# Edge-message graph layer with gated update, layer norm and multi-head attention

A Trainium2 kernel in raw Bass, and a series of changes to it. Each change is traced through the code, then its result is given.

The kernel turns the adjacency matrix into at most 1152 edge slots, held as nine chunks of 128 in three batches, and takes a dense path when `flag` is 0. The Vector engine builds one-hot matrices and index columns, TensorE selects and aggregates through PSUM, ScalarE counts and evacuates, and the Pool queue gathers rows of `edge_table` and of `x` by indirect DMA. Source features `xg` come from one-hot matmuls over three bf16 parts of `x` for the first `CPE` chunks, and from DMA for the rest. A gated update with layer norm then feeds graph attention, a residual and a second layer norm. Each engine runs its own instruction stream, and only explicit semaphore counts order the streams; on the Vector engine `link` and `slink` wait for the engine's own completions.

## The inputs

The reference program's inputs, by name, type and shape:

~~~text
x: float32 [512, 128]
adj: int32 [512, 512]
L0_gnn_edge_table: float32 [262144, 128]
L0_gnn_w_ih: float32 [384, 128]
L0_gnn_w_hh: float32 [384, 128]
L0_gnn_b_ih: float32 [384]
L0_gnn_b_hh: float32 [384]
L1_gnn_W: float32 [4, 128, 32]
L1_gnn_a: float32 [4, 64, 1]
~~~

## The kernel

This version passes the check below. Parts that the changes do not touch are left out, as marked.

~~~python
from contextlib import ExitStack
import concourse.bass as bass
from concourse import mybir
F32 = mybir.dt.float32
F16 = mybir.dt.float16
BF16 = mybir.dt.bfloat16
U32 = mybir.dt.uint32
I32 = mybir.dt.int32
ALU = mybir.AluOpType
ACT = mybir.ActivationFunctionType
P = 128
EPS = 1e-5
SLOPE = 0.2
NEG = -1e30
POS_MAX = 2040.0
AX = mybir.AxisListType.X
def build_gnn(nc, x, adj, edge_table, w_ih, w_hh, b_ih, b_hh, w_gat, a_gat, out):
    N, H = x.shape
    Q = N // P
    NH, _, D = w_gat.shape
    G = 4
    NBUF = 2
    NC = 9
    B = 3
    CPE = 5
    NB = NC // B
    S = NC * P
    BROWS = 96
    BS = B * P
    NGROUP = N // G
    AHEAD = 2
    assert H == P and NH * D == H and Q == 4
    with ExitStack() as ctx:
        def sb(name, shape, dt=F32):
            return ctx.enter_context(nc.sbuf_tensor(name, shape, dt))
        def ps(name, shape, dt=F32):
            return ctx.enter_context(nc.psum_tensor(name, shape, dt))
        def sem(name):
            return ctx.enter_context(nc.semaphore(name))
        x_sb = sb("x_sb", [P, Q, H])
        x_half = sb("x_half", [P, Q, H])
        x_il = sb("x_il", [P, Q, H])
        adj_i = sb("adj_i", [P, Q, N], I32)
        wih_sb = sb("wih_sb", [P, 3, H])
        whh_sb = sb("whh_sb", [P, 3, H])
        bias4 = sb("bias4", [BROWS, 4, H])
        bias_hh = sb("bias_hh", [BROWS, 2, H])
        bias_lo = sb("bias_lo", [BROWS, 4, H])
        bias_mid = sb("bias_mid", [BROWS, 4, H], BF16)
        bias3 = sb("bias3", [BROWS, 4, H], BF16)
        wcat = sb("wcat", [P, H + 2 * NH])
        a_col = sb("a_col", [P, 2])
        ident = sb("ident", [P, P])
        headmask = sb("headmask", [P, NH])
        adj_f_all = sb("adj_f", [P, Q, N])
# ... lines 56 to 151 left out
        vmax = sb("vmax", [P, NH])
        m1 = sb("m1", [P, NH])
        nmax = sb("nmax", [P, NH])
        e_sb = T_buf[:].rearrange("p b g f -> p (b g f)")[:, NH * N:2 * NH * N].rearrange("p (n j) -> p n j", n=NH)
        p_sb = prod[:].rearrange("p b g f -> p (b g f)")[:, 0:NH * N].rearrange("p (n j) -> p n j", n=NH)
        rsum = sb("rsum", [P, NH])
        rinv = sb("rinv", [P, NH])
        pT = prod[:].rearrange("p b g f -> p (b g f)")[:, NH * N:2 * NH * N].rearrange("p (n q i) -> p n q i", n=NH, q=Q)
        hp = g_t2
        out_sb = g_n
        ps_gate = [ps(f"ps_gate{k}", [P, Q, H]) for k in range(4)]
        ps_v = ps_gate
        ps_t = [ps(f"ps_t{k}", [P, 4, P]) for k in range(2)]
        ps_a = ps("ps_a", [P, Q, P])
        ps_b = ps("ps_b", [P, 512])
        sel_bank = [ps_t[k][:].rearrange("p q i -> p (q i)") for k in range(2)]
        xg_bank = [ps_a[:].rearrange("p q i -> p (q i)"), sel_bank[0]]
        rrow_bank = sel_bank + [xg_bank[0]]
        proj_bank = [t.rearrange("p q f -> p (q f)")[:, 0:2 * (H + 2 * NH)].rearrange("p (q f) -> p q f", q=2)
                     for t in (ps_a[:], ps_gate[1][:])]
        agg_bank = ps_b[:]
        z_bank = ps_gate[0][:].rearrange("p q h -> p (q h)")
        mean_bank = ps_b[0:1, 0:H]
        zT_bank = [ps_b[:], ps_a[:].rearrange("p q i -> p (q i)"), ps_gate[1][:].rearrange("p q h -> p (q h)")]
        hg_bank = [ps_gate[2][:].rearrange("p q h -> p (q h)"), ps_gate[3][:].rearrange("p q h -> p (q h)"),
                   ps_gate[1][:].rearrange("p q h -> p (q h)")]
        num_bank = [ps_t[k][:].rearrange("p q i -> p (q i)")[:, 0:2 * (H + NH)].rearrange("p (q f) -> p q f", q=2)
                    for k in range(2)]
        row_bank = ps_gate[3][:].rearrange("p q h -> p (q h)")
        ps_ab = [ps_a[:].rearrange("p q i -> p (q i)"), ps_b[:]]
        s_x = sem("s_x"); s_xi = sem("s_xi"); s_adj = [sem(f"s_adj{q}") for q in range(Q)]; s_w = sem("s_w"); s_bias = sem("s_bias"); s_ac = sem("s_ac")
        s_T = [sem(f"s_T{b}") for b in range(NBUF)]
        s_const = sem("s_const"); s_bz = sem("s_bz"); s_bsum = sem("s_bsum"); s_bhi = sem("s_bhi"); s_bres = sem("s_bres"); s_bmid = sem("s_bmid"); s_bias3 = sem("s_bias3"); s_abd = sem("s_abd")
        s_wide = sem("s_wide"); s_wa = sem("s_wa"); s_wacp = sem("s_wacp")
        s_adjf = sem("s_adjf"); s_neg = sem("s_neg")
        s_tp = sem("s_tp"); s_tc = sem("s_tc")
        s_prod = sem("s_prod"); s_acol = sem("s_acol"); s_agg = sem("s_agg"); s_aggc = sem("s_aggc")
        s_gate = sem("s_gate"); s_rz = sem("s_rz"); s_dv = sem("s_dv"); s_nn = sem("s_nn"); s_npre = sem("s_npre")
        s_var = sem("s_var"); s_rstd = sem("s_rstd"); s_x1 = sem("s_x1")
        s_h = sem("s_h"); s_hc = sem("s_hc"); s_v = sem("s_v")
        s_e = sem("s_e"); s_p = sem("s_p"); s_pt = sem("s_pt"); s_ptc = sem("s_ptc"); s_att = sem("s_att")
        s_slot = sem("s_slot"); s_whh = sem("s_whh"); s_sidx = sem("s_sidx"); s_xs = [sem(f"s_xs{c}") for c in range(NC)]; s_h3 = sem("s_h3"); s_hres = sem("s_hres"); s_hnc = sem("s_hnc"); s_basec = sem("s_basec"); s_adjTp = sem("s_adjTp"); s_adjT = sem("s_adjT"); s_x1T = sem("s_x1T"); s_uc = sem("s_uc"); s_ri = sem("s_ri"); s_iota = sem("s_iota"); s_c16 = sem("s_c16"); s_x3 = sem("s_x3"); s_scan = sem("s_scan"); s_sq = sem("s_sq")
        s_sum = sem("s_sum"); s_base = sem("s_base"); s_tot = sem("s_tot"); s_flag = sem("s_flag"); s_pos = sem("s_pos")
        s_hn = sem("s_hn"); s_row = sem("s_row"); s_sel = sem("s_sel"); s_cnt = sem("s_cnt"); s_idx = sem("s_idx")
        s_cast = sem("s_cast"); s_jr = sem("s_jr"); s_jrc = sem("s_jrc"); s_col = sem("s_col"); s_c32 = sem("s_c32")
        s_rr = sem("s_rr"); s_rrc = sem("s_rrc"); s_xg = sem("s_xg"); s_xgc = sem("s_xgc")
        s_edge = [sem(f"s_edge{c}") for c in range(NC)]
        s_ep = sem("s_ep"); s_rT = sem("s_rT"); s_aggs = sem("s_aggs"); s_aggT = sem("s_aggT")
        s_emp = sem("s_emp"); s_er = sem("s_er"); s_erc = sem("s_erc"); s_new = sem("s_new")
        s_uv3 = sem("s_uv3"); s_z = sem("s_z"); s_zs = sem("s_zs"); s_zT = sem("s_zT"); s_zm = sem("s_zm"); s_mT = sem("s_mT")
        s_hg = sem("s_hg"); s_mean = sem("s_mean"); s_meanc = sem("s_meanc"); s_ze = sem("s_ze"); s_pe = sem("s_pe")
        s_vals = sem("s_vals"); s_num = sem("s_num"); s_ds = sem("s_ds"); s_dd = sem("s_dd"); s_pl = sem("s_pl")
        s_il = sem("s_il"); s_rnum = sem("s_rnum"); s_v3 = sem("s_v3"); s_vhi = sem("s_vhi"); s_vres = sem("s_vres"); s_vmid = sem("s_vmid"); s_o = sem("s_o"); s_out = sem("s_out")
        x_v = x.rearrange("(p q) h -> p q h", q=Q)
        out_v = out.rearrange("(t p) h -> p t h", p=P)
        adj_v = adj.rearrange("(p q) j -> p q j", q=Q)
        T_v = edge_table.rearrange("(i p q) h -> i p (q h)", p=P, q=Q)
        block = ctx.enter_context(nc.Block())
        def batch(b):
            return slice(b * BS, (b + 1) * BS)
        @block.sync
        def _(sp):
            for q in range(Q):
                sp.dma_start(adj_i[:, q], adj_v[:, q]).then_inc(s_adj[q], 16)
            sp.dma_start(x_sb[:], x.rearrange("(t p) h -> p t h", p=P)).then_inc(s_x, 16)
            sp.dma_start(whh_sb[:], w_hh.rearrange("(g p) h -> p g h", p=P)).then_inc(s_whh, 16)
            sp.dma_start(wih_sb[:], w_ih.rearrange("(g p) h -> p g h", p=P)).then_inc(s_w, 16)
            sp.dma_start(wcat[:, 0:H].rearrange("p (n d) -> p n d", n=NH), w_gat.rearrange("n p d -> p n d"))\
                .then_inc(s_w, 16)
            sp.dma_start(x_il[:], x_v).then_inc(s_xi, 16)
            with nc.allow_non_contiguous_dma(reason="256 attention weights"):
                for n in range(NH):
                    sp.dma_start(a_col[n * D:(n + 1) * D, :],
                                 a_gat[n, :, 0].rearrange("(k d) -> d k", k=2)).then_inc(s_ac, 16)
            sp.wait_ge(s_flag, 1)
            sparse = sp.value_load(flag[0:1, 0:1], min_val=0, max_val=1)
            with sp.If(sparse == 0):
                for b in range(NBUF):
                    sp.dma_start(T_buf[:, b], T_v[b * G:(b + 1) * G].rearrange("i p f -> p i f")).then_inc(s_T[b], 16)
                with sp.Fori(0, NGROUP // NBUF - 1) as it:
                    for b in range(NBUF):
                        sp.wait_ge(s_prod, it * NBUF + b + 1)
                        src = T_v[bass.ds((it * NBUF + b + NBUF) * G, G)].rearrange("i p f -> p i f")
                        sp.dma_start(T_buf[:, b], src).then_inc(s_T[b], 16)
            for k in range(2):
                sp.wait_ge(s_o, 2 * k + 2)
                sp.dma_start(out_v[:, 2 * k:2 * k + 2], out_sb[:, 2 * k:2 * k + 2]).then_inc(s_out, 16)
            sp.wait_ge(s_out, 32)
        @block.gpsimd
        def _(pool):
            nc.gpsimd.memset(ident[:], 0.0).then_inc(s_const, 1)
            nc.gpsimd.memset(headmask[:], 1.0).then_inc(s_const, 1)
            nc.gpsimd.memset(upper16[:], 0.0).then_inc(s_const, 1)
            nc.gpsimd.iota(iota_s[:], [[1, S]], base=0, channel_multiplier=0,
                           allow_small_or_imprecise_dtypes=True).then_inc(s_iota, 1)
            nc.gpsimd.iota(node_id[:], [[1, Q]], base=0, channel_multiplier=Q,
                           allow_small_or_imprecise_dtypes=True).then_inc(s_iota, 1)
            nc.gpsimd.iota(slot_id[:], [[P, NC]], base=0, channel_multiplier=1,
                           allow_small_or_imprecise_dtypes=True).then_inc(s_iota, 1)
            pool.wait_ge(s_const, 3)
            nc.gpsimd.affine_select(out=ident[:], in_=ident[:], compare_op=ALU.not_equal, fill=1.0, base=0,
                                    pattern=[[-1, P]], channel_multiplier=1).then_inc(s_const, 1)
            nc.gpsimd.affine_select(out=headmask[:], in_=headmask[:], compare_op=ALU.is_ge, fill=0.0, base=0,
                                    pattern=[[-D, NH]], channel_multiplier=1).then_inc(s_const, 1)
            nc.gpsimd.affine_select(out=upper16[:], in_=upper16[:], compare_op=ALU.is_ge, fill=1.0, base=0,
                                    pattern=[[-1, P]], channel_multiplier=1).then_inc(s_const, 1)
            pool.wait_ge(s_const, 6)
            nc.gpsimd.affine_select(out=headmask[:], in_=headmask[:], compare_op=ALU.is_ge, fill=0.0, base=D - 1,
                                    pattern=[[D, NH]], channel_multiplier=-1).then_inc(s_const, 1)
            pool.wait_ge(s_bias, 48)
            nc.gpsimd.tensor_tensor(bias4[:, 0:2], bias4[:, 0:2], bias_hh[:], ALU.add).then_inc(s_bsum, 1)
            pool.wait_ge(s_bhi, 1)
            nc.gpsimd.tensor_tensor(bias_lo[:], bias4[:], bias3[:], ALU.subtract).then_inc(s_bres, 1)
            pool.wait_ge(s_bres, 1)
            pool.wait_ge(s_xi, 16)
            nc.gpsimd.tensor_copy(x3[:, 0], x_il[:]).then_inc(s_x3, 1)
            pool.wait_ge(s_x3, 1)
            pool.wait_ge(s_bmid, 2)
            nc.gpsimd.tensor_tensor(bias3[64:96], bias_lo[64:96], bias_mid[64:96], ALU.subtract).then_inc(s_bias3, 1)
            pool.wait_ge(s_bias3, 1)
            nc.gpsimd.tensor_tensor(xres[:], x_il[:], x3[:, 0], ALU.subtract).then_inc(s_x3, 1)
            pool.wait_ge(s_x3, 2)
            nc.gpsimd.tensor_copy(x3[:, 1], xres[:]).then_inc(s_x3, 1)
            pool.wait_ge(s_x3, 3)
            nc.gpsimd.tensor_tensor(x3[:, 2], xres[:], x3[:, 1], ALU.subtract).then_inc(s_x3, 1)
            for b in range(NB):
                pool.wait_ge(s_idx, b + 1)
                for c in range(b * B, (b + 1) * B):
                    nc.gpsimd.indirect_dma_start(
                        out=edge[:, c], out_offset=None, in_=edge_table,
                        in_offset=bass.IndirectOffsetOnAxis(ap=eidx[:, c:c + 1], axis=0)).then_inc(s_edge[c], 16)
                if (b + 1) * B > CPE:
                    pool.wait_ge(s_sidx, b - CPE // B + 1)
                    for c in range(max(b * B, CPE), (b + 1) * B):
                        nc.gpsimd.indirect_dma_start(
                            out=xg[:, c], out_offset=None, in_=x,
                            in_offset=bass.IndirectOffsetOnAxis(ap=sidx[:, c:c + 1], axis=0)).then_inc(s_xs[c], 16)
            pool.wait_ge(s_flag, 1)
            sparse = pool.value_load(flag[0:1, 0:1], min_val=0, max_val=1)
            with pool.If(sparse == 0):
# ... lines 292 to 324 left out
            def count(b):
                for c in range(b * B, (b + 1) * B):
                    act.wait_ge(s_sel, c + 1)
                    nc.scalar.activation(sgn[:, c % 2, 0:N - 1], sel_bank[c % 2][:, 0:N - 1], ACT.Sign, scale=-1.0,
                                         bias=slot_half[:, c:c + 1], accum_out=cnt[:, c:c + 1])
                    nc.scalar.copy(row1[:, c:c + 1], sel_bank[c % 2][:, N - 1:N]).then_inc(s_cnt, 1)
            def keep_jrow(b):
                act.wait_ge(s_jr, b + 1)
                nc.scalar.copy(jrow[:, batch(b)], row_bank[:, 0:BS]).then_inc(s_jrc, 1)
            def keep_xg(b):
                act.wait_ge(s_xg, b + 1)
                n = min(B, CPE - b * B)
                nc.scalar.copy(xg[:, b * B:b * B + n].rearrange("p c h -> p (c h)"), xg_bank[b][:, 0:n * P])\
                    .then_inc(s_xgc, 1)
# ... lines 339 to 425 left out
            def select(first, end):
                pe.wait_ge(s_pos, 1)
                for c in range(first, end):
                    pe.wait_ge(s_row, c + 1)
                    if c >= 2:
                        pe.wait_ge(s_cnt, c - 1)
                    for q in range(Q):
                        mm = nc.tensor.matmul(sel_bank[c % 2], rowhot[:, q, c * P:(c + 1) * P], pos[:, q],
                                              start=(q == 0), stop=(q == Q - 1))
                    mm.then_inc(s_sel, 1)
            def source_row(b):
                pe.wait_ge(s_cast, b + 1)
                if b == 0:
                    pe.wait_ge(s_hnc, 1)
                else:
                    pe.wait_ge(s_jrc, b)
                for c in range(b * B, (b + 1) * B):
                    mm = nc.tensor.matmul(row_bank[:, (c - b * B) * P:(c - b * B + 1) * P], jcast[:, c], ident16[:],
                                          start=True, stop=True)
                mm.then_inc(s_jr, 1)
            def target_row(b):
                for c in range(b * B, (b + 1) * B):
                    mm = nc.tensor.matmul(rrow_bank[b][0:NH, (c - b * B) * P:(c - b * B + 1) * P], rcast[:, c],
                                          ident16[:], start=True, stop=True)
                mm.then_inc(s_rr, 1)
            def source_features(b):
                pe.wait_ge(s_col, b + 1)
                pe.wait_ge(s_x3, 4)
                if b >= 1:
                    pe.wait_ge(s_cnt, NC)
                for c in range(b * B, min((b + 1) * B, CPE)):
                    for q in range(Q):
                        for k in range(3):
                            mm = nc.tensor.matmul(xg_bank[b][:, (c - b * B) * P:(c - b * B + 1) * P],
                                                  colhot[:, q, c * P:(c + 1) * P], x3[:, k, q],
                                                  start=(q == 0 and k == 0), stop=(q == Q - 1 and k == 2))
                mm.then_inc(s_xg, 1)
            def aggregate(b):
                for c in range(b * B, (b + 1) * B):
                    pe.wait_ge(s_rT, c + 1)
                    pe.wait_ge(s_ep, c + 1)
                    mm = nc.tensor.matmul(agg_bank, eprod[:, c], rowhotT[:, c], start=(c == 0), stop=(c == NC - 1))
                if b == NB - 1:
                    mm.then_inc(s_aggs, 1)
            def hidden(k, g):
                for q in range(Q):
                    nc.tensor.matmul(ps_gate[k][:, q], xT[:, q], wT[:, 4 + g], start=(q == 0), stop=False,
                                     skip_group_check=True)
            def add_bias(k):
                for q in range(Q):
                    mm = nc.tensor.matmul(ps_gate[k][:, q], ones16[0:BROWS], bias3[:, k], start=(k == 2 and q == 0),
                                          stop=(k == 3), skip_group_check=True)
                return mm
# ... lines 479 to 581 left out
                def add_mean(k):
                    for q in range(2 * k, 2 * k + 2):
                        nc.tensor.matmul(num_bank[k][:, q % 2], erow[:, q], meanrow[:], start=(q % 2 == 0), stop=False,
                                         skip_group_check=True)
# ... lines 586 to 601 left out
                def gather_h(first, end):
                    for c in range(first, end):
                        out_c = hg_bank[c // B][:, (c % B) * P:(c % B + 1) * P]
                        for q in range(Q):
                            for k in range(3):
                                mm = nc.tensor.matmul(out_c, colhot[:, q, c * P:(c + 1) * P], h3[:, k, q],
                                                      start=(q == 0 and k == 0), stop=(q == Q - 1 and k == 2))
                    if end % B == 0:
                        mm.then_inc(s_hg, 1)
# ... lines 611 to 626 left out
                def scatter(chunks, tiles):
                    for c in chunks:
                        pe.wait_ge(s_v3, c // B + 1)
                        for q in tiles:
                            for k in range(3):
                                mm = nc.tensor.matmul(num_bank[q // 2][:, q % 2], rowhot_num[:, c, q], vals3[:, k, c],
                                                      start=False, stop=(c == NC - 1 and k == 2), skip_group_check=True)
                    return mm
# ... lines 635 to 638 left out
        def _(dve):
            chain = [0]
            def link(ins):
                chain[0] += 1
                ins.then_inc(s_dv, 1)
                dve.wait_ge(s_dv, chain[0])
            nc.vector.memset(bias4[:], 0.0).then_inc(s_bz, 1)
            nc.vector.memset(warm[:], 0.0).then_inc(s_bz, 1)
            nc.vector.memset(bias_hh[:], 0.0).then_inc(s_bz, 1)
            nc.vector.memset(ones_adj[:], 1.0).then_inc(s_c16, 1)
            nc.vector.memset(ones16[:], 1.0).then_inc(s_c16, 1)
            nc.vector.memset(ones_f[:], 1.0).then_inc(s_c16, 1)
            nc.vector.memset(deg_pad[:, 0:Q], 0.0)
            nc.vector.memset(mhalf[:], -0.5)
            nc.vector.memset(meanrow[:, H:H + NH], 1.0)
            nc.vector.memset(rrow[:, 0:1], -1.0)
            nc.vector.memset(rrow[:, S + 1:S + 2], -1.0)
            dve.wait_ge(s_c16, 1)
            for q in range(Q):
                dve.wait_ge(s_adj[q], 16)
                t = nc.vector.tensor_tensor_scan(prefix[:, q], ones_adj[:], adj_i[:, q], 0.0, ALU.mult, ALU.add)
            link(t)
            link(nc.vector.tensor_copy(deg16, prefix[:, :, N - 1]))
            nc.vector.tensor_reduce(sums[:, 1:2], deg16, AX, ALU.add).then_inc(s_sum, 1)
            nc.vector.tensor_scalar(empty[:], deg16, 0.0, None, ALU.is_equal).then_inc(s_emp, 1)
            dve.wait_ge(s_const, 7)
            nc.vector.tensor_copy(ident16[:], ident[:])
            dve.wait_ge(s_iota, 3)
            nc.vector.tensor_scalar(slot_half[:], slot_id[:], 0.5, None, ALU.add).then_inc(s_slot, 1)
            dve.wait_ge(s_base, 1)
            nc.vector.tensor_tensor(cum[:], ps_b[:, 0:Q], deg16, ALU.add)
            nc.vector.tensor_copy(base[:], ps_b[:, 0:Q]).then_inc(s_basec, 1)
            dve.wait_ge(s_basec, 1)
            def row_onehot(first, end):
                slots = slice(first * P, end * P)
                n = (end - first) * P
                if first > 0:
                    dve.wait_ge(s_row, first)
                for q in range(Q):
                    nc.vector.tensor_scalar(is_ge[:, q, 0:n], iota_s[:, slots], base[:, q:q + 1], None, ALU.is_ge)
                    t = nc.vector.tensor_scalar(is_lt[:, q, 0:n], iota_s[:, slots], cum[:, q:q + 1], None, ALU.is_lt)
                link(t)
                nc.vector.tensor_tensor(rowhot[:, :, slots], is_ge[:, :, 0:n], is_lt[:, :, 0:n], ALU.mult)\
                    .then_inc(s_row, end - first)
            row_onehot(0, 1)
            for q in range(Q):
                t = nc.vector.tensor_scalar(pos[:, q], prefix[:, q], base[:, q:q + 1], POS_MAX, ALU.add, ALU.min)
            link(t)
            nc.vector.tensor_scalar(pos[:, :, N - 1], node_id[:], 1.0, None, ALU.add).then_inc(s_pos, 1)
            row_onehot(1, B)
            dve.wait_ge(s_ac, 16 * NH)
            nc.vector.tensor_scalar(a_bd[:, 0], headmask[:], a_col[:, 0:1], None, ALU.mult)
            nc.vector.tensor_scalar(a_bd[:, 1], headmask[:], a_col[:, 1:2], None, ALU.mult).then_inc(s_abd, 1)
            def edge_index(b):
                cs = slice(b * B, (b + 1) * B)
                dve.wait_ge(s_cnt, (b + 1) * B)
                link(nc.vector.tensor_scalar(rowoff[:, cs], row1[:, cs], float(N), (N - 1) / 2 - N, ALU.mult, ALU.add))
                link(nc.vector.scalar_tensor_tensor(eidx_f[:, cs], cnt[:, cs], 0.5, rowoff[:, cs], ALU.mult, ALU.add))
                nc.vector.tensor_scalar(eidx[:, cs], eidx_f[:, cs], 0.0, float(N * N - 1), ALU.max, ALU.min)\
                    .then_inc(s_idx, 1)
            def source_and_target(b):
                cs = slice(b * B, (b + 1) * B)
                nc.vector.tensor_scalar(jcast[:, cs], cnt[:, cs].unsqueeze(2).broadcast_to([P, B, P]),
                                        0.5, (N - 1) / 2, ALU.mult, ALU.add)
                nc.vector.tensor_copy(rcast[:, cs], row1[:, cs].unsqueeze(2).broadcast_to([P, B, NH])).then_inc(s_cast, 1)
                if (b + 1) * B > CPE:
                    link(nc.vector.tensor_scalar(sidx_f[:, cs], cnt[:, cs], 0.5, (N - 1) / 2, ALU.mult, ALU.add))
                    nc.vector.tensor_scalar(sidx[:, cs], sidx_f[:, cs], 0.0, float(N - 1), ALU.max, ALU.min)\
                        .then_inc(s_sidx, 1)
                link(nc.vector.tensor_scalar(row0[:, cs], row1[:, cs], -1.0, None, ALU.add))
            def col_onehot(b):
                dve.wait_ge(s_jrc, b + 1)
                for q in range(Q):
                    t = nc.vector.tensor_scalar(colhot[:, q, batch(b)], jrow[:, batch(b)], node_id[:, q:q + 1], None,
                                                ALU.is_equal)
                t.then_inc(s_col, 1)
            def row_onehot_T(b):
                for c in range(b * B, (b + 1) * B):
                    nc.vector.tensor_scalar(rowhotT[:, c], iota_s[:, 0:N], row0[:, c:c + 1], None, ALU.is_equal)\
                        .then_inc(s_rT, 1)
            def products(b):
                if b * B < CPE:
                    dve.wait_ge(s_xgc, b + 1)
                for c in range(b * B, (b + 1) * B):
                    dve.wait_ge(s_edge[c], 16)
                    if c >= CPE:
                        dve.wait_ge(s_xs[c], 16)
                    nc.vector.tensor_tensor(eprod[:, c], edge[:, c], xg[:, c], ALU.mult).then_inc(s_ep, 1)
            row_onehot(B, 2 * B)
            edge_index(0)
            source_and_target(0)
            row_onehot(2 * B, NC)
            dve.wait_ge(s_tot, 1)
            link(nc.vector.tensor_copy(totals[:], ps_b[:, 0:2]))
            link(nc.vector.tensor_tensor(same[:], totals[:, 0:1], totals[:, 1:2], ALU.is_equal))
            nc.vector.scalar_tensor_tensor(flag[:], totals[:, 1:2], float(S), same[:], ALU.is_le, ALU.mult)\
                .then_inc(s_flag, 1)
            edge_index(1)
            source_and_target(1)
            col_onehot(0)
            row_onehot_T(0)
            edge_index(2)
            col_onehot(1)
            source_and_target(2)
            products(0)
            row_onehot_T(1)
            products(1)
            row_onehot_T(2)
            col_onehot(2)
            products(2)
            nc.vector.tensor_copy(iota_il[:], iota_s[:, 0:N].rearrange("s (p q) -> s q p", q=Q)).then_inc(s_il, 1)
            dve.wait_ge(s_il, 1)
            for c in range(NC):
                nc.vector.tensor_scalar(rowhot_num[:, c], iota_il[:],
                                        row0[:, c:c + 1], None, ALU.is_equal).then_inc(s_rnum, 1)
            nc.vector.tensor_scalar(x_half[:], x_sb[:], 0.5, None, ALU.mult)
            sparse = dve.value_load(flag[0:1, 0:1], min_val=0, max_val=1)
            with dve.If(sparse == 0):
                nc.vector.tensor_copy(adj_f, adj_i[:]).then_inc(s_adjf, 1)
                dve.wait_ge(s_wacp, 1)
                nc.vector.tensor_copy(wa_wide[:], wcat[:, H:H + NH].unsqueeze(2).broadcast_to([P, NH, P])).then_inc(s_wide, 1)
                nc.vector.tensor_scalar(negm.rearrange("p q (j s) -> p q j s", j=Q),
                                        adj_i[:].rearrange("p q (s j) -> p q j s", j=Q), 0.0, NEG, ALU.is_le, ALU.mult)\
                    .then_inc(s_neg, 1)
                dve.wait_ge(s_xi, 16)
                with dve.Fori(0, NGROUP // NBUF) as it:
                    for b in range(NBUF):
                        dve.wait_ge(s_T[b], it * 16 + 16)
                        dve.wait_ge(s_agg, it * NBUF + AHEAD)
                        xb = x_il[:].rearrange("p q h -> p (q h)").unsqueeze(1).broadcast_to([P, G, Q * H])
                        nc.vector.tensor_tensor(prod[:, b % 2], T_buf[:, b], xb, ALU.mult).then_inc(s_prod, 1)
            dve.wait_ge(s_rz, 1)
            link(nc.vector.scalar_tensor_tensor(g_t[:], g_r[:], 1.0, hn_sb[:], ALU.add, ALU.mult))
            dve.wait_ge(s_gate, 2)
            nc.vector.scalar_tensor_tensor(g_n[:], g_t[:], 0.5, ps_gate[2][:], ALU.mult, ALU.add).then_inc(s_npre, 1)
            dve.wait_ge(s_rz, 2)
            nc.vector.scalar_tensor_tensor(g_t2[:], g_z[:], 3.0, x_half[:], ALU.add, ALU.mult)
            dve.wait_ge(s_nn, 1)
            link(nc.vector.scalar_tensor_tensor(y[:], g_z[:], 1.0, g_n[:], ALU.subtract, ALU.mult))
            link(nc.vector.scalar_tensor_tensor(y[:], y[:], -0.5, g_t2[:], ALU.mult, ALU.add))
            def statistics(src, half, count):
                for q in range(Q):
                    for f in range(half, half + count):
                        t = nc.vector.bn_stats(st6[:, q, f], src[:, q, f * H // 2:(f + 1) * H // 2])
                return t
            def normalise(src, dst, done, k, link):
                for q in range(Q):
                    t = nc.vector.bn_aggr(mv[:, q], st6[:, q])
                link(t)
                nc.vector.tensor_scalar(epsv[:], mv[:, :, 1], EPS, None, ALU.add).then_inc(s_var, 1)
                dve.wait_ge(s_rstd, k)
                for q in range(Q):
                    nc.vector.tensor_scalar(dst[:, q], src[:, q], mv[:, q, 0:1], rstd[:, q:q + 1],
                                            ALU.subtract, ALU.mult).then_inc(done, 1)
            def residual(q, count):
                tiles = slice(q, q + count)
                return nc.vector.tensor_tensor(y[:].rearrange("p n (q d) -> p n q d", q=Q)[:, :, tiles],
                                               x1[:].rearrange("p n (q d) -> p n q d", q=Q)[:, :, tiles],
                                               hp[:].rearrange("p q (n d) -> p n q d", n=NH)[:, :, tiles], ALU.add)
            link(statistics(y, 0, 2))
            normalise(y, x1, s_x1, 1, link)
            dve.wait_ge(s_rrc, NB)
            link(nc.vector.tensor_tensor(newrow[:], rrow[:, 1:S + 2], rrow[:, 0:S + 1], ALU.not_equal))
            nc.vector.tensor_scalar(newrow[:], newrow[:], NEG, None, ALU.mult).then_inc(s_new, 1)
            def keep_uv():
                dve.wait_ge(s_h, 2)
                for k in range(2):
                    t = nc.vector.tensor_copy(u_sb[:, 2 * k:2 * k + 2], proj_bank[k][:, :, H:H + 2 * NH])
                t.then_inc(s_uc, 1)
                dve.wait_ge(s_uc, 1)
            steps = [0]
            def slink(ins):
                steps[0] += 1
                ins.then_inc(s_ds, 1)
                dve.wait_ge(s_ds, steps[0])
            with dve.If(sparse == 0):
                keep_uv()
                dve.wait_ge(s_v, 1)
                with dve.Fori(0, Q) as t:
                    at = [0]
                    per = 5 + NH
                    def tlink(ins):
                        at[0] += 1
                        ins.then_inc(s_dd, 1)
                        dve.wait_ge(s_dd, t * per + at[0])
                    u_t = u_sb[:, bass.ds(t, 1), NH:2 * NH].rearrange("p a n -> p (a n)")
                    for n in range(NH):
# ... lines 826 to 840 left out
                    dve.wait_ge(s_p, t * NH + NH)
                    nc.vector.reciprocal(rinv[:], rsum[:]).then_inc(s_ri, 1)
                    dve.wait_ge(s_ri, t + 1)
                    dve.wait_ge(s_att, t + 1)
                    tlink(nc.vector.tensor_tensor(hp[:, bass.ds(t, 1)].rearrange("p a (n d) -> p (a n) d", n=NH),
# ... lines 846 to 850 left out
            with dve.Else():
# ... lines 852 to 855 left out
                slink(nc.vector.tensor_tensor(uv3[:, :, :, 1], u_sb[:], uv3[:, :, :, 0], ALU.subtract))
                nc.vector.tensor_tensor(uv3[:, :, :, 2], uvres[:], uv3[:, :, :, 1], ALU.subtract).then_inc(s_uv3, 1)
                dve.wait_ge(s_h3, 1)
                for k in range(2):
                    t = nc.vector.tensor_tensor(hres[:, 2 * k:2 * k + 2], proj_bank[k][:, :, 0:H],
                                                h3[:, 0, 2 * k:2 * k + 2], ALU.subtract)
                t.then_inc(s_hres, 1)
                dve.wait_ge(s_h3, 2)
                nc.vector.tensor_tensor(h3[:, 2], hres[:], h3[:, 1], ALU.subtract).then_inc(s_h3, 1)
                dve.wait_ge(s_z, 1)
                slink(nc.vector.tensor_reduce(z_sb[:], z_bank[:, 0:NC * 3 * NH].rearrange("p (c n k) -> p c n k", c=NC, n=NH),
                                              AX, ALU.add))
                nc.vector.scalar_tensor_tensor(z2[:], z_sb[:], SLOPE, z_sb[:], ALU.mult, ALU.max).then_inc(s_zs, 1)
                for b in range(NB):
                    dve.wait_ge(s_zT, b + 1)
                    first = 0.0 if b == 0 else zmax_f[:, b * BS - 1:b * BS]
                    slink(nc.vector.tensor_tensor_scan(zmax_f[:, batch(b)], newrow[:, batch(b)], zT_bank[b][0:NH, 0:BS],
                                                       first, ALU.add, ALU.max))
                nc.vector.tensor_tensor_scan(zmax[:, ::-1], newrow[:, S:0:-1], zmax_f[:, ::-1],
                                             0.0, ALU.add, ALU.max).then_inc(s_zm, 1)
                dve.wait_ge(s_mT, 1)
                nc.vector.tensor_tensor(z_sb[:], z2[:], z_bank[:, 0:NC * NH].rearrange("p (c n) -> p c n", c=NC),
                                        ALU.subtract).then_inc(s_ze, 1)
                dve.wait_ge(s_pe, 1)
                def weigh(b):
                    cs = slice(b * B, (b + 1) * B)
                    nc.vector.tensor_copy(vals[:, cs, H:H + NH], p_edge[:, cs])
                    dve.wait_ge(s_hg, b + 1)
                    nc.vector.tensor_tensor(vals[:, cs, 0:H].rearrange("p c (n d) -> p c n d", n=NH),
                                            hg_bank[b][:, 0:BS].rearrange("p (c n d) -> p c n d", c=B, n=NH),
                                            p_edge[:, cs].unsqueeze(3).broadcast_to([P, B, NH, D]), ALU.mult)\
                        .then_inc(s_vals, 1)
                def residue(b):
                    cs = slice(b * B, (b + 1) * B)
                    dve.wait_ge(s_vhi, b + 1)
                    nc.vector.tensor_tensor(vals[:, cs], vals[:, cs], vals3[:, 0, cs], ALU.subtract).then_inc(s_vres, 1)
                def last_part(b):
                    cs = slice(b * B, (b + 1) * B)
                    dve.wait_ge(s_vmid, b + 1)
                    nc.vector.tensor_tensor(vals3[:, 2, cs], vals[:, cs], vals3[:, 1, cs], ALU.subtract).then_inc(s_v3, 1)
                weigh(0)
                residue(0)
                weigh(1)
                last_part(0)
                residue(1)
                last_part(1)
                weigh(2)
                residue(2)
                last_part(2)
                for k in range(2):
                    dve.wait_ge(s_num, k + 1)
                    slink(nc.vector.reciprocal(dinv[:, 2 * k:2 * k + 2], num_bank[k][:, :, H:H + NH]))
                    slink(nc.vector.tensor_tensor(hp[:, 2 * k:2 * k + 2].rearrange("p q (n d) -> p q n d", n=NH),
                                                  num_bank[k][:, :, 0:H].rearrange("p q (n d) -> p q n d", n=NH),
                                                  dinv[:, 2 * k:2 * k + 2].unsqueeze(3).broadcast_to([P, 2, NH, D]),
                                                  ALU.mult))
                    slink(residual(2 * k, 2))
                    t = statistics(y, k, 1)
                slink(t)
                normalise(y, out_sb, s_o, 2, slink)
_INS = ["x", "adj", "L0_gnn_edge_table", "L0_gnn_w_ih", "L0_gnn_w_hh", "L0_gnn_b_ih", "L0_gnn_b_hh",
        "L1_gnn_W", "L1_gnn_a"]
def kernel(**inputs):
    import numpy as _np
    import concourse.bacc as _bacc
    from concourse import mybir as _mybir
    from concourse.bass_utils import run_bass_kernel_spmd as _run
    nc = _bacc.Bacc("TRN2", target_bir_lowering=False, num_devices=1)
    arrays, args = {}, []
    for name in _INS:
        a = _np.ascontiguousarray(inputs[name])
        arrays[f"in_{name}"] = a
        args.append(nc.dram_tensor(f"in_{name}", a.shape, _mybir.dt.from_np(a.dtype), kind="ExternalInput").ap())
    out = nc.dram_tensor("out_0", inputs["x"].shape, F32, kind="ExternalOutput").ap()
    build_gnn(nc, *args, out)
    r = _run(nc, [arrays], core_ids=[0])
    return r.results[0]["out_0"]
~~~

## The check

Each version is built for the chip and then run in the instruction-level simulator with its race detector on. The run must end, and the outputs must be finite and agree with the reference within bounds. A version can fail by a data race (a PSUM bank conflict among them), a semaphore race, a deadlock, NaN or inf, wrong values, a read of memory that it has not written, or a refusal by the build. The simulator fills memory that was never written with NaN and refuses most reads of bytes that still belong to an earlier tile.

## Change 1, to the kernel above

~~~diff
--- before.py
+++ after.py
@@ -728,6 +728,9 @@
             edge_index(0)
             source_and_target(0)
             row_onehot(2 * B, NC)
+            edge_index(1)
+            source_and_target(1)
+            col_onehot(0)
             dve.wait_ge(s_tot, 1)
             link(nc.vector.tensor_copy(totals[:], ps_b[:, 0:2]))
             link(nc.vector.tensor_tensor(same[:], totals[:, 0:1], totals[:, 1:2], ALU.is_equal))
~~~

The diff adds calls to `edge_index(1)`, `source_and_target(1)` and `col_onehot(0)` before the `s_tot` wait, while the existing calls after the `flag` write stay. Two things are to be checked: whether the counts of `s_idx`, `s_cast`, `s_sidx` and `s_col` still name the batch that each waiter needs, and whether every write to `eidx`, `sidx`, `jcast`, `rcast` and `colhot` is ordered against that buffer's readers.

Each call of `edge_index` adds one to `s_idx`, so the calls for batches 0, 1, 1, 2 give 1, 2, 3, 4. The Pool loop waits for `b + 1`, and its wait for 3 is met by the repeated `edge_index(1)`, before `eidx[:, 6:9]` is written. `s_cast` and `s_sidx` run one ahead in the same way, and the repeated `col_onehot(0)` meets the wait for `s_col` 2 before batch 1 is built.

The first `edge_index(1)` writes `eidx[:, 3:6]` and raises `s_idx` to 2. Pool then issues the gather with `ap=eidx[:, c:c + 1]` for chunk 3, and only `s_edge[3]` at 16 ends that read. Up to the repeated write the Vector engine waits on `s_jrc`, `s_tot`, `s_cnt` and its own `s_dv`; its wait on `s_edge[3]` stands later, in `products(1)`.

So the repeated write of `eidx[:, 3:6]` races with the gather. It is met before the count fault, because that same write raises `s_idx` to 3. Both calls compute equal values, so this overwrite alone changes no index; the early release of batch 2 can let a gather read columns that are not yet written.

Verdict: it fails with a data race.

Result: the version failed with a data race.

~~~text
RaceCondition: Single-core race (core 0)
WRITE(eidx) without proper synchronization with prior op READ(eidx) that updates s_edge3 to 16, but this WRITE only waited on s_edge3 >= 0.
Prior Instruction I-164 :  PL DMACopy out=[dt.float32@edge_set+384:[[1152, 128], [1, 128]]] in=[dt.float32@in_L0_gnn_edge_table_set:[[128, 262144], [1, 128]], dt.uint32@eidx_set+3:[[9, 128], [1, 1]], R[Pool_last_index_162]] queue=qPoolDynamic mode=Copy oob_is_err=True cce_op=AluOpType.bypass single_packet=False ant_dge_precooked=False  update:S[s_edge3]+=16
[cut]
~~~

## Change 2, to the kernel above

This one passes the check and is taken as given; a later change starts from it.

~~~diff
--- before.py
+++ after.py
@@ -179,29 +179,36 @@
                     for k in range(2)]
         row_bank = ps_gate[3][:].rearrange("p q h -> p (q h)")
         ps_ab = [ps_a[:].rearrange("p q i -> p (q i)"), ps_b[:]]
-        s_x = sem("s_x"); s_xi = sem("s_xi"); s_adj = [sem(f"s_adj{q}") for q in range(Q)]; s_w = sem("s_w"); s_bias = sem("s_bias"); s_ac = sem("s_ac")
-        s_T = [sem(f"s_T{b}") for b in range(NBUF)]
-        s_const = sem("s_const"); s_bz = sem("s_bz"); s_bsum = sem("s_bsum"); s_bhi = sem("s_bhi"); s_bres = sem("s_bres"); s_bmid = sem("s_bmid"); s_bias3 = sem("s_bias3"); s_abd = sem("s_abd")
-        s_wide = sem("s_wide"); s_wa = sem("s_wa"); s_wacp = sem("s_wacp")
-        s_adjf = sem("s_adjf"); s_neg = sem("s_neg")
-        s_tp = sem("s_tp"); s_tc = sem("s_tc")
-        s_prod = sem("s_prod"); s_acol = sem("s_acol"); s_agg = sem("s_agg"); s_aggc = sem("s_aggc")
-        s_gate = sem("s_gate"); s_rz = sem("s_rz"); s_dv = sem("s_dv"); s_nn = sem("s_nn"); s_npre = sem("s_npre")
-        s_var = sem("s_var"); s_rstd = sem("s_rstd"); s_x1 = sem("s_x1")
-        s_h = sem("s_h"); s_hc = sem("s_hc"); s_v = sem("s_v")
+        s_x = sem("s_x"); s_xi = sem("s_xi"); s_adj = [sem(f"s_adj{q}") for q in range(Q)]; s_w = sem("s_w")
+        s_whh = sem("s_whh"); s_bias = sem("s_bias"); s_ac = sem("s_ac")
+        s_bz = sem("s_bz"); s_c16 = sem("s_c16"); s_iota = sem("s_iota"); s_const = sem("s_const")
+        s_slot = sem("s_slot"); s_il = sem("s_il"); s_bsum = sem("s_bsum"); s_bhi = sem("s_bhi")
+        s_bres = sem("s_bres"); s_bmid = sem("s_bmid"); s_bias3 = sem("s_bias3"); s_x3 = sem("s_x3")
+        s_abd = sem("s_abd"); s_wa = sem("s_wa"); s_wacp = sem("s_wacp")
+        s_tp = sem("s_tp"); s_tc = sem("s_tc"); s_er = sem("s_er"); s_erc = sem("s_erc")
+        s_sum = sem("s_sum"); s_sq = sem("s_sq"); s_base = sem("s_base"); s_basec = sem("s_basec")
+        s_tot = sem("s_tot"); s_flag = sem("s_flag"); s_emp = sem("s_emp")
+        s_row = sem("s_row"); s_pos = sem("s_pos"); s_sel = sem("s_sel"); s_cnt = sem("s_cnt"); s_idx = sem("s_idx")
+        s_sidx = sem("s_sidx"); s_cast = sem("s_cast"); s_rT = sem("s_rT"); s_rnum = sem("s_rnum")
+        s_jr = sem("s_jr"); s_jrc = sem("s_jrc"); s_rr = sem("s_rr"); s_rrc = sem("s_rrc"); s_col = sem("s_col")
+        s_new = sem("s_new")
+        s_edge = [sem(f"s_edge{c}") for c in range(NC)]; s_xs = [sem(f"s_xs{c}") for c in range(NC)]
+        s_xg = sem("s_xg"); s_xgc = sem("s_xgc"); s_ep = sem("s_ep"); s_aggs = sem("s_aggs"); s_aggT = sem("s_aggT")
+        s_hn = sem("s_hn"); s_hnc = sem("s_hnc"); s_gate = sem("s_gate"); s_rz = sem("s_rz"); s_npre = sem("s_npre")
+        s_nn = sem("s_nn"); s_var = sem("s_var"); s_rstd = sem("s_rstd"); s_x1 = sem("s_x1"); s_o = sem("s_o")
+        s_h = sem("s_h"); s_x1T = sem("s_x1T"); s_uc = sem("s_uc"); s_uv3 = sem("s_uv3"); s_h3 = sem("s_h3")
+        s_hres = sem("s_hres"); s_mean = sem("s_mean"); s_meanc = sem("s_meanc")
+        s_z = sem("s_z"); s_zs = sem("s_zs"); s_zT = sem("s_zT"); s_zm = sem("s_zm"); s_mT = sem("s_mT")
+        s_ze = sem("s_ze"); s_pe = sem("s_pe"); s_hg = sem("s_hg"); s_vals = sem("s_vals"); s_vhi = sem("s_vhi")
+        s_vres = sem("s_vres"); s_vmid = sem("s_vmid"); s_v3 = sem("s_v3"); s_num = sem("s_num")
+        s_rcp = sem("s_rcp")
+        s_T = [sem(f"s_T{b}") for b in range(NBUF)]; s_adjf = sem("s_adjf"); s_adjTp = sem("s_adjTp")
+        s_adjT = sem("s_adjT"); s_prod = sem("s_prod"); s_acol = sem("s_acol"); s_agg = sem("s_agg")
+        s_aggc = sem("s_aggc"); s_wide = sem("s_wide"); s_neg = sem("s_neg"); s_hc = sem("s_hc"); s_v = sem("s_v")
         s_e = sem("s_e"); s_p = sem("s_p"); s_pt = sem("s_pt"); s_ptc = sem("s_ptc"); s_att = sem("s_att")
-        s_slot = sem("s_slot"); s_whh = sem("s_whh"); s_sidx = sem("s_sidx"); s_xs = [sem(f"s_xs{c}") for c in range(NC)]; s_h3 = sem("s_h3"); s_hres = sem("s_hres"); s_hnc = sem("s_hnc"); s_basec = sem("s_basec"); s_adjTp = sem("s_adjTp"); s_adjT = sem("s_adjT"); s_x1T = sem("s_x1T"); s_uc = sem("s_uc"); s_ri = sem("s_ri"); s_iota = sem("s_iota"); s_c16 = sem("s_c16"); s_x3 = sem("s_x3"); s_scan = sem("s_scan"); s_sq = sem("s_sq")
-        s_sum = sem("s_sum"); s_base = sem("s_base"); s_tot = sem("s_tot"); s_flag = sem("s_flag"); s_pos = sem("s_pos")
-        s_hn = sem("s_hn"); s_row = sem("s_row"); s_sel = sem("s_sel"); s_cnt = sem("s_cnt"); s_idx = sem("s_idx")
-        s_cast = sem("s_cast"); s_jr = sem("s_jr"); s_jrc = sem("s_jrc"); s_col = sem("s_col"); s_c32 = sem("s_c32")
-        s_rr = sem("s_rr"); s_rrc = sem("s_rrc"); s_xg = sem("s_xg"); s_xgc = sem("s_xgc")
-        s_edge = [sem(f"s_edge{c}") for c in range(NC)]
-        s_ep = sem("s_ep"); s_rT = sem("s_rT"); s_aggs = sem("s_aggs"); s_aggT = sem("s_aggT")
-        s_emp = sem("s_emp"); s_er = sem("s_er"); s_erc = sem("s_erc"); s_new = sem("s_new")
-        s_uv3 = sem("s_uv3"); s_z = sem("s_z"); s_zs = sem("s_zs"); s_zT = sem("s_zT"); s_zm = sem("s_zm"); s_mT = sem("s_mT")
-        s_hg = sem("s_hg"); s_mean = sem("s_mean"); s_meanc = sem("s_meanc"); s_ze = sem("s_ze"); s_pe = sem("s_pe")
-        s_vals = sem("s_vals"); s_num = sem("s_num"); s_ds = sem("s_ds"); s_dd = sem("s_dd"); s_pl = sem("s_pl")
-        s_il = sem("s_il"); s_rnum = sem("s_rnum"); s_v3 = sem("s_v3"); s_vhi = sem("s_vhi"); s_vres = sem("s_vres"); s_vmid = sem("s_vmid"); s_o = sem("s_o"); s_out = sem("s_out")
+        s_ri = sem("s_ri")
+        s_dv = sem("s_dv"); s_ds = sem("s_ds"); s_dd = sem("s_dd")
+        s_out = sem("s_out")
         x_v = x.rearrange("(p q) h -> p q h", q=Q)
         out_v = out.rearrange("(t p) h -> p t h", p=P)
         adj_v = adj.rearrange("(p q) j -> p q j", q=Q)
@@ -728,14 +735,14 @@
             edge_index(0)
             source_and_target(0)
             row_onehot(2 * B, NC)
+            edge_index(1)
+            source_and_target(1)
+            col_onehot(0)
             dve.wait_ge(s_tot, 1)
             link(nc.vector.tensor_copy(totals[:], ps_b[:, 0:2]))
             link(nc.vector.tensor_tensor(same[:], totals[:, 0:1], totals[:, 1:2], ALU.is_equal))
             nc.vector.scalar_tensor_tensor(flag[:], totals[:, 1:2], float(S), same[:], ALU.is_le, ALU.mult)\
                 .then_inc(s_flag, 1)
-            edge_index(1)
-            source_and_target(1)
-            col_onehot(0)
             row_onehot_T(0)
             edge_index(2)
             col_onehot(1)
~~~

## Change 3, to the kernel above

~~~diff
--- before.py
+++ after.py
@@ -22,7 +22,7 @@
     NBUF = 2
     NC = 9
     B = 3
-    CPE = 5
+    CPE = 4
     NB = NC // B
     S = NC * P
     BROWS = 96
~~~

The diff lowers `CPE` from 5 to 4, so chunk 4 of `xg` comes from an indirect DMA instead of the matmul path. Two things are to be checked: whether `source_features`, `keep_xg`, the gather loop and `products` agree on which chunks each path fills, and whether the `s_sidx` count awaited before each gather guarantees that its `sidx` columns are written.

With `CPE` at 4, `source_features(0)` loops over chunks 0 to 2 and `source_features(1)` over `range(3, 4)`, so `mm` exists and still raises `s_xg`. In `keep_xg`, `n` is 3 and then `min(3, 4 - 3)`, which is 1: only `xg[:, 3:4]` is copied. The gather skips batch 0 because 3 > 4 is false, takes 4 and 5 in batch 1 from `max(b * B, CPE)`, and 6 to 8 in batch 2. `products` waits on `s_xgc` for batches 0 and 1 and on `s_xs[c]` from chunk 4 up. Nine chunks have one writer and one matching wait each.

`source_and_target` writes `sidx[:, 3:6]` and `sidx[:, 6:9]` and raises `s_sidx` to 1 and 2 on those writes. Pool awaits `b - CPE // B + 1`; 4 // 3 is 1, so it awaits 1 and 2. Column 4 lies in 3:6 and is written before its gather.

The index `0.5 * cnt + (N - 1) / 2` equals the `jcast` value that `col_onehot` matches with `node_id`, so the DMA fetches the same row of `x`.

Verdict: it passes the check.

Result: the version passed the check.

## Change 4, on top of change 2

~~~diff
--- before.py
+++ after.py
@@ -22,7 +22,7 @@
     NBUF = 2
     NC = 9
     B = 3
-    CPE = 5
+    CPE = 4
     NB = NC // B
     S = NC * P
     BROWS = 96
@@ -909,16 +909,23 @@
                 weigh(2)
                 residue(2)
                 last_part(2)
-                for k in range(2):
+                def reciprocals(k):
                     dve.wait_ge(s_num, k + 1)
-                    slink(nc.vector.reciprocal(dinv[:, 2 * k:2 * k + 2], num_bank[k][:, :, H:H + NH]))
-                    slink(nc.vector.tensor_tensor(hp[:, 2 * k:2 * k + 2].rearrange("p q (n d) -> p q n d", n=NH),
-                                                  num_bank[k][:, :, 0:H].rearrange("p q (n d) -> p q n d", n=NH),
-                                                  dinv[:, 2 * k:2 * k + 2].unsqueeze(3).broadcast_to([P, 2, NH, D]),
-                                                  ALU.mult))
-                    slink(residual(2 * k, 2))
-                    t = statistics(y, k, 1)
-                slink(t)
+                    return nc.vector.reciprocal(dinv[:, 2 * k:2 * k + 2], num_bank[k][:, :, H:H + NH])
+                def divide(k):
+                    return nc.vector.tensor_tensor(hp[:, 2 * k:2 * k + 2].rearrange("p q (n d) -> p q n d", n=NH),
+                                                   num_bank[k][:, :, 0:H].rearrange("p q (n d) -> p q n d", n=NH),
+                                                   dinv[:, 2 * k:2 * k + 2].unsqueeze(3).broadcast_to([P, 2, NH, D]),
+                                                   ALU.mult)
+                slink(reciprocals(0))
+                slink(divide(0))
+                slink(residual(0, 2))
+                reciprocals(1).then_inc(s_rcp, 1)
+                statistics(y, 0, 1)
+                dve.wait_ge(s_rcp, 1)
+                slink(divide(1))
+                slink(residual(2, 2))
+                slink(statistics(y, 1, 1))
                 normalise(y, out_sb, s_o, 2, slink)
 _INS = ["x", "adj", "L0_gnn_edge_table", "L0_gnn_w_ih", "L0_gnn_w_hh", "L0_gnn_b_ih", "L0_gnn_b_hh",
         "L1_gnn_W", "L1_gnn_a"]
~~~

The diff lowers `CPE` to 4 and unrolls the closing loop, issuing the second reciprocal ahead of `statistics(y, 0, 1)` with its completion counted on `s_rcp`. Two things are to be checked: whether each read of `dinv`, `hp`, `y` and `st6` in the new order follows a wait covering its write, and whether the gather's `s_sidx` waits and `products`' waits cover every `xg` chunk under the new split.

The first `reciprocals`, `divide` and `residual` each pass through `slink`, so `dinv[:, 0:2]`, `hp[:, 0:2]` and the first 64 columns of each `y` tile are complete before their readers. `reciprocals(1)` writes `dinv[:, 2:4]` and raises `s_rcp` to 1. `statistics(y, 0, 1)` reads only those finished columns, and `dve.wait_ge(s_rcp, 1)` stands before `divide(1)`. `residual(2, 2)` writes columns 64:128, and its `slink` precedes `statistics(y, 1, 1)`. The first half of `st6` carries no increment, but the Vector engine's queue is a strict FIFO, as the Trainium skill's PSUM page says, and three linked operations follow before `bn_aggr`; the skill's VectorE page reports that one Vector operation between a write and its read already removes the stale read. In the version it starts from that half was not counted either, so awaiting `s_num` 2 ahead of it closes no circle.

With `CPE` at 4, matmuls fill chunks 0 to 3, and the gathers fill 4 and 5 in batch 1 and 6 to 8 in batch 2. `s_sidx` is raised to 1 and 2 after `sidx[:, 3:6]` and `sidx[:, 6:9]`, and `b - CPE // B + 1` awaits 1 and 2. `products` waits on `s_xgc` 1 and 2, and on `s_xs[c]` from chunk 4 up.

Verdict: it passes the check.

Result: the version passed the check.
